# A change to a kernel

A Trainium2 kernel in Tile for eight cores. Each change is traced through the code before it is run; then its result is given, and at the end why.

## The inputs

From the reference program:

~~~python
kernel_name = 'mk_seq_postln_d1_jaxref_r8_b64897'
~~~

The reference program's inputs, by name, type and shape, before any split over the cores:

~~~text
L0_attn_x: bfloat16 [16, 512, 128]
L0_attn_W_disp: bfloat16 [128, 256]
L0_attn_W_val: bfloat16 [128, 128]
L0_attn_rel_pos_emb: bfloat16 [64, 16]
L0_attn_W_strain: bfloat16 [16, 16]
L0_attn_W_pos: bfloat16 [16, 16]
L0_attn_W_bond: bfloat16 [16, 1]
L0_attn_W_dmg: bfloat16 [16, 16]
L0_attn_b_dmg: bfloat16 [16]
L0_attn_W_dmg_out: bfloat16 [16, 1]
L0_attn_b_dmg_out: bfloat16 [1]
L0_attn_W_cproj: bfloat16 [128, 128]
L0_ffn_w1_w: bfloat16 [512, 128]
L0_ffn_w1_s: bfloat16 [512]
L0_ffn_w2_w: bfloat16 [512, 128]
L0_ffn_w2_s: bfloat16 [512]
L0_ffn_h1_w: bfloat16 [512, 512]
L0_ffn_h1_s: bfloat16 [512]
L0_ffn_h2_w: bfloat16 [512, 512]
L0_ffn_h2_s: bfloat16 [512]
L0_ffn_w3_w: bfloat16 [128, 512]
L0_ffn_w3_s: bfloat16 [128]
~~~

## The kernel

This version passes the check below.

~~~python
import numpy as np
import ml_dtypes
import concourse.bass as bass
from concourse import mybir
BF = mybir.dt.bfloat16
F32 = mybir.dt.float32
ACTF = mybir.ActivationFunctionType
OP = mybir.AluOpType
AX = mybir.AxisListType
NB = 2
T = 512
C = 128
NH = 16
HZ = 64
PAD = 64
W = PAD + 256 + 2
NCORE = 8
CHUNKS = [(0, 0, 256), (0, 256, 256), (1, 0, 256), (1, 256, 256)]
NEG = -1.0e30
def input_shard_spec():
    return {"L0_attn_x": (("core_a", "core_b", "hbm"), None, None)}
def _bf(a):
    return np.ascontiguousarray(a.astype(ml_dtypes.bfloat16))
def _window(t, dims, off):
    base = t[:]
    return bass.AP(base.tensor, base.offset + off, [list(base.ap[0])] + [list(d) for d in dims])
def kernel(tc, ins, outs):
    nc = tc.nc
    out = outs[0]
    x_d = ins["L0_attn_x"]
    dve, act, pe, pool, sp = nc.vector, nc.scalar, nc.tensor, nc.gpsimd, nc.sync
    r128 = np.arange(128)
    ident_d = nc.inline_tensor(_bf(np.eye(128)), name="ident_c")
    nident_d = nc.inline_tensor(_bf(-np.eye(128)), name="nident_c")
    bd_d = nc.inline_tensor(_bf((r128[:, None] // 16) == (r128[None, :] // 16)), name="bd_c")
    selrep_d = nc.inline_tensor(_bf((r128[:, None] % 16) == (r128[None, :] % 16)), name="selrep_c")
    j64 = np.arange(64)
    pick = (j64[None, :] % 16 == r128[:, None] % 16) & (j64[None, :] // 32 == (j64[None, :] % 32) // 16)
    pick_d = nc.inline_tensor(_bf(pick), name="pick_c")
    wm = np.zeros((128, 4, 32), np.float32)
    for p in range(2):
        for hf in range(2):
            for r in range(128):
                wm[r, p * 2 + hf, p * 16 + hf * 8 + r // 16] = 1.0
    wmask_d = nc.inline_tensor(_bf(wm.reshape(128, 128)), name="wmask_c")
    mask8 = np.where(np.arange(8)[None, :] >= (r128[:, None] // 16), 0.0, NEG).astype(np.float32)
    mask8_d = nc.inline_tensor(np.ascontiguousarray(mask8), name="mask8_c")
    with (
        tc.sbuf_pool(name="const", bufs=1) as cp,
        tc.sbuf_pool(name="big", bufs=1) as bp,
        tc.sbuf_pool(name="work", bufs=2) as wp,
        tc.tile_pool(name="dram", bufs=2, space=bass.MemoryType.DRAM) as dp,
        tc.psum_pool(name="ps_red", bufs=2) as pr,
        tc.psum_pool(name="ps_pp", bufs=1) as pq,
        tc.psum_pool(name="ps_acc", bufs=1) as pa,
        tc.psum_pool(name="ps_wrk", bufs=3) as pw,
        tc.manual_schedule(),
    ):
        def cload(name, src, shape, dt=BF, eng=sp):
            t = cp.tile(shape, dt, name=name)
            eng.dma_start(out=t[:], in_=src)
            return t
        def rep16(key, inner):
            a = ins[key][:]
            return bass.AP(a.tensor, a.offset, [[0, 8]] + inner)
        xc = [cp.tile([128, n // 128, 128], BF, name=f"xc{i}") for i, (_, _, n) in enumerate(CHUNKS)]
        def load_x(ci):
            b, t0, n = CHUNKS[ci]
            sp.dma_start(out=xc[ci][:], in_=x_d[b, t0:t0 + n].rearrange("(p i) c -> p i c", p=128))
        mhalf = cp.tile([128, 8], F32, name="mhalf")
        dummy = cp.tile([128, 1], F32, name="dummy")
        one = cp.tile([128, 1], F32, name="one")
        pool.memset(one[:], 1.0)
        pool.memset(dummy[:], 0.0)
        pool.memset(mhalf[:], -0.5)
        load_x(0)
        ident = cload("ident", ident_d[:], [128, 128], eng=act)
        act.activation(dummy[:], dummy[:], ACTF.Gelu)
        wdisp = cload("wdisp", ins["L0_attn_W_disp"][:], [128, 256])
        wdmg16 = cload("wdmg16", rep16("L0_attn_W_dmg", [[16, 16], [1, 16]]), [128, 16])
        bdm = cload("bdm", bd_d[:], [128, 128])
        wstr16 = cload("wstr16", rep16("L0_attn_W_strain", [[16, 16], [1, 16]]), [128, 16])
        vecs = cp.tile([128, 4], BF, name="vecs")
        with nc.allow_non_contiguous_dma(reason="tiny"):
            s = ins["L0_attn_W_pos"][:]
            wpos_r = cload("wpos_r", bass.AP(s.tensor, s.offset, [[16, 16], [0, 8], [1, 16]]), [16, 8, 16], eng=act)
            relT = cload("relT", ins["L0_attn_rel_pos_emb"][:].rearrange("j d -> d j"), [16, 64], eng=act)
            sp.dma_start(out=vecs[:, 0:1], in_=rep16("L0_attn_b_dmg", [[1, 16], [1, 1]]))
            nident = cload("nident", nident_d[:], [128, 128])
            sp.dma_start(out=vecs[:, 1:2], in_=rep16("L0_attn_W_bond", [[1, 16], [1, 1]]))
            sp.dma_start(out=vecs[:, 2:3], in_=rep16("L0_attn_W_dmg_out", [[1, 16], [1, 1]]))
            a = ins["L0_attn_b_dmg_out"][:]
            sp.dma_start(out=vecs[0:1, 3:4], in_=bass.AP(a.tensor, a.offset, [[0, 1], [1, 1]]))
        wmask = cload("wmask", wmask_d[:], [128, 128])
        wval = cload("wval", ins["L0_attn_W_val"][:], [128, 128])
        mask8 = cload("mask8", mask8_d[:], [128, 8], F32)
        PLAN = (("w1", 1, 4, 0), ("w2", 1, 4, 4), ("h1", 4, 4, 8), ("h2", 4, 4, 12), ("w3", 4, 1, 16))
        sb = cp.tile([128, 20], BF, name="ffn_sb")
        with nc.allow_non_contiguous_dma(reason="tiny"):
            for nm, ko, mo, o in PLAN:
                sp.dma_start(out=sb[:, o:o + mo], in_=ins[f"L0_ffn_{nm}_s"][:].rearrange("(m p) -> p m", p=128))
        raws = {
            nm: cload(f"raw_{nm}", ins[f"L0_ffn_{nm}_w"][:].rearrange("(m p) k -> p m k", p=128), [128, mo, ko * 128])
            for nm, ko, mo, o in PLAN
        }
        selrep = cload("selrep", selrep_d[:], [128, 128])
        wcp = cp.tile([128, 128], BF, name="wcp")
        wcp_src = ins["L0_attn_W_cproj"][:].rearrange("(h e) c -> e h c", e=8)
        for e in range(8):
            sp.dma_start(out=wcp[16 * e:16 * e + 16, :], in_=wcp_src[e])
        load_x(1)
        pick = cload("pick", pick_d[:], [128, 64])
        for ci in range(2, len(CHUNKS)):
            load_x(ci)
        wdmg = cp.tile([128, 128], BF, name="wdmg")
        wstr = cp.tile([128, 128], BF, name="wstr")
        bdmg = cp.tile([128, 1], F32, name="bdmg")
        P = cp.tile([128, 64], F32, name="P")
        Pn = cp.tile([128, 64], F32, name="Pn")
        g0 = [cp.tile([128, 1], BF, name=f"g0_{i}") for i in range(2)]
        wred = [cp.tile([128, 4, 32], BF, name=f"wred{i}") for i in range(2)]
        ones = cp.tile([1, 128], BF, name="ones")
        brow = cp.tile([1, 256], BF, name="brow")
        wf = cp.tile([128, 2], F32, name="wf")
        ST = [dict() for _ in CHUNKS]
        wT = {}
        def wrk(dt=F32):
            return pw.tile([128, 512], dt, name="wrk")
        def setup(ci):
            b, t0, n = CHUNKS[ci]
            fast = ci == 0
            S = ST[ci]
            nt = n // 128
            AT = [bp.tile([128, 4, W], BF, name=f"AT{q}", bufs=2) for q in range(2)]
            VT = bp.tile([128, W], BF, name="VT", bufs=2)
            VW = bp.tile([128, 8, 256 + 56], BF, name="VW", bufs=2)
            DD = bp.tile([128, 2, 256], BF, name="DD", bufs=2)
            S.update(AT=AT, VT=VT, VW=VW, DD=DD)
            if t0 == 0:
                pool.memset(AT[0][:, :, 0:PAD], 0.0)
            pt = wrk(BF)
            for i in range(nt):
                pe.transpose(pt[:, 128 * i:128 * i + 128], xc[ci][:, i, :], ident[:])
            xT = bp.tile([128, 256], BF, name="xT", bufs=2)
            dve.tensor_copy(
                xT[:, 0:n].rearrange("c (p i) -> c i p", i=nt), pt[:, 0:n].rearrange("c (i p) -> c i p", i=nt)
            )
            yield
            dT = bp.tile([128, 2, 256], BF, name="dT", bufs=2)
            def two_halves(lhs, rhs, dst):
                if fast:
                    for hf in (1, 0):
                        ps = wrk()
                        pe.matmul(ps[:, 0:n], lhs(hf), rhs(hf), start=True, stop=True)
                        if hf:
                            act.activation(dst[:, 1], ps[:, 0:n], ACTF.Copy)
                        else:
                            dve.tensor_copy(dst[:, 0], ps[:, 0:n])
                else:
                    ps = wrk()
                    for hf in range(2):
                        pe.matmul(ps[:, n * hf:n * hf + n], lhs(hf), rhs(hf), start=True, stop=True)
                    dve.tensor_copy(dst, ps[:, 0:2 * n].rearrange("p (a t) -> p a t", a=2))
            two_halves(lambda hf: wdisp[:, 128 * hf:128 * hf + 128], lambda hf: xT[:, 0:n], dT[:, :, 0:n])
            if fast:
                for w16, wt in ((wdmg16, wdmg), (wstr16, wstr)):
                    dve.tensor_tensor(
                        wt[:].rearrange("p (a b) -> p a b", b=16), w16[:].unsqueeze(1).broadcast_to([128, 8, 16]),
                        bdm[:].rearrange("p (a b) -> p a b", b=16), op=OP.mult,
                    )
                dve.tensor_copy(bdmg[:], vecs[:, 0:1])
            yield
            if t0 > 0:
                pool.tensor_copy(AT[0][:, :, 0:PAD], ST[ci - 1]["AT"][0][:, :, CHUNKS[ci - 1][2]:CHUNKS[ci - 1][2] + PAD])
            for br, wt in ((1, wdmg), (0, wstr)):
                dst = AT[0][:, 2 * br:2 * br + 2, PAD:PAD + n]
                two_halves(lambda hf: wt[:], lambda hf: dT[:, hf, 0:n], dst)
                if br == 1:
                    dve.tensor_scalar(DD[:, :, 0:n], dst, bdmg[:], None, op0=OP.subtract)
                    if fast:
                        ppos = wrk()
                        pe.matmul(ppos[:, 0:64], wpos_r[:].rearrange("p a b -> p (a b)"), relT[:], start=True, stop=True)
                        act.activation(Pn[:], ppos[:, 0:64], ACTF.Copy, scale=-1.0)
                else:
                    pool.tensor_copy(AT[1][:, :, 1:1 + PAD + n], AT[0][:, :, 0:PAD + n])
                if not fast:
                    yield
            if fast:
                yield
                dve.tensor_scalar(P[:], Pn[:], -1.0, None, op0=OP.mult)
                dve.tensor_copy(wf[:], vecs[:, 1:3])
                for i, sc in enumerate((P[:, 63:64], bdmg[:])):
                    act.activation(g0[i][:], sc, ACTF.Gelu)
                for i in range(2):
                    dve.tensor_scalar(wred[i][:].rearrange("p a b -> p (a b)"), wmask[:], wf[:, i:i + 1], None, op0=OP.mult)
                pool.memset(ones[:], 1.0)
                dve.tensor_copy(brow[:], vecs[0:1, 3:4].broadcast_to([1, 256]))
                yield
            if t0 == 0:
                pool.memset(VT[:, 0:PAD], 0.0)
            else:
                pool.tensor_copy(VT[:, 0:PAD], ST[ci - 1]["VT"][:, CHUNKS[ci - 1][2]:CHUNKS[ci - 1][2] + PAD])
            ps = wrk()
            pe.matmul(ps[:, 0:n], wval[:], xT[:, 0:n], start=True, stop=True)
            dve.tensor_copy(VT[:, PAD:PAD + n], ps[:, 0:n])
            for l in range(8):
                sp.dma_start(out=VW[16 * l:16 * l + 16, :, 0:n + 56], in_=VT[:, 8 - l:8 - l + n + 56])
            yield
        def ffn_setup():
            sf = cp.tile([128, 20], F32, name="ffn_sf")
            dve.tensor_copy(sf[:, 0:17], sb[:, 0:17])
            for nm, ko, mo, o in PLAN:
                raw = raws[nm]
                for m in range(mo):
                    dve.tensor_scalar(raw[:, m, :], raw[:, m, :], sf[:, o + m:o + m + 1], None, op0=OP.mult)
                yield
                tt = cp.tile([128, ko, mo * 128], BF, name=f"{nm}_T")
                for k in range(ko):
                    pt = wrk(BF)
                    for m in range(mo):
                        pe.transpose(pt[:, 128 * m:128 * m + 128], raw[:, m, 128 * k:128 * k + 128], ident[:])
                    dve.tensor_copy(tt[:, k, :], pt[:, 0:mo * 128])
                    if k % 2 == 1 or k == ko - 1:
                        yield
                wT[nm] = tt
        def keep_warm(k):
            t = pq.tile([128, 2, 512], F32, name="pp")
            for _ in range(k):
                pe.matmul(t[:, 0, :], ident[:], wT["h1"][:, 0, :], start=True, stop=True)
        def geo(ci, g, p):
            b, t0, n = CHUNKS[ci]
            c0 = 8 * g if t0 == 0 else 0
            k0 = 1 if (g == 0 and p == 0) else 0
            return n, c0, n - c0, k0
        TILES = {}
        def pre_pool(s):
            ci, g, p = s
            n, c0, n1, k0 = geo(ci, g, p)
            apt = wp.tile([128, 4, 2, 256], BF, name="apt", bufs=5)
            TILES[s] = dict(apt=apt)
            AT = ST[ci]["AT"]
            for k in range(k0, 4):
                L = 8 * g + 2 * k + p
                src, bias = AT[0][:, 0:2, PAD + c0:PAD + n], Pn[:, 63 - L:64 - L]
                if s == (0, 0, 0) and k > 1:
                    act.activation(apt[:, k, :, 0:n1], src, ACTF.Identity, bias=bias)
                else:
                    eng = dve if s == (0, 0, 0) or (s == (0, 0, 1) and k > 1) else pool
                    eng.tensor_scalar(apt[:, k, :, 0:n1], src, 1.0, bias, op0=OP.mult, op1=OP.add)
        def pre_dve(s):
            ci, g, p = s
            n, c0, n1, k0 = geo(ci, g, p)
            AT, DD, apt = ST[ci]["AT"], ST[ci]["DD"], TILES[s]["apt"]
            pre = wp.tile([128, 6, 2, 256], BF, name="pre", bufs=5)
            TILES[s]["pre"] = pre
            off = PAD + p + c0 - (8 * g + p)
            nd = 2 - k0
            dve.tensor_tensor(
                _window(pre, [[5 * 512, nd], [256, 2], [1, n1]], 5 * 512 * k0),
                _window(AT[p], [[-2, nd], [W, 2], [1, n1]], 2 * W + off - 2 * k0),
                _window(DD, [[0, nd], [256, 2], [1, n1]], c0), op=OP.subtract,
            )
            dve.tensor_tensor(
                pre[:, 1 + k0:5, :, 0:n1],
                _window(AT[p], [[-2, 4 - k0], [W, 2], [1, n1]], off - 2 * k0),
                apt[:, k0:4, :, 0:n1], op=OP.subtract,
            )
        def pre_pe(s):
            ci, g, p = s
            n, c0, n1, k0 = geo(ci, g, p)
            AT, DD = ST[ci]["AT"], ST[ci]["DD"]
            one = n <= 128
            pp = pq.tile([128, 2, 2, 128 if one else 256], F32, name="pp")
            TILES[s]["pp"] = pp
            for j in range(2):
                L = 8 * g + 2 * (2 + j) + p
                pe.matmul(
                    pp[:, j, :, 0:n1], ident[:], AT[0][:, 2:4, PAD + c0 - L:PAD + n - L], start=(j == 0 or not one), stop=False
                )
            for j in range(2):
                pe.matmul(pp[:, j, :, 0:n1], nident[:], DD[:, :, c0:n], start=False, stop=(j == 1 or not one))
        def gelu(s):
            ci, g, p = s
            n, c0, n1, k0 = geo(ci, g, p)
            tl = TILES[s]
            pre = tl["pre"]
            i0, i1 = 2 * k0, 6
            gl = wp.tile([128, 2, 2, 256], BF, name="gl", bufs=3)
            tl["gl"] = gl
            def from_psum():
                act.activation(gl[:, :, :, 0:n1], tl["pp"][:, :, :, 0:n1], ACTF.Gelu)
            if s == (0, 0, 0):
                from_psum()
            act.activation(pre[:, i0:i1, :, 0:n1], pre[:, i0:i1, :, 0:n1], ACTF.Gelu)
            if s != (0, 0, 0):
                from_psum()
        def red(s, from_psum):
            ci, g, p = s
            n, c0, n1, k0 = geo(ci, g, p)
            tl = TILES[s]
            if p == 0 and not from_psum:
                TILES["acc"] = pr.tile([128, 2, 256], F32, name="red")
            acc = tl["acc"] = TILES["acc"]
            if p == 0 and not from_psum:
                pe.matmul(acc[:, 1, 0:n1], ones[:], brow[:, 0:n1], start=True, stop=False)
            for br in (0, 1):
                for hf in range(2):
                    for k in range(4):
                        if (br == 1 and k >= 2) != from_psum:
                            continue
                        if k0 and k == 0:
                            rhs = _window(g0[br], [[0, n1]], 0)
                        elif br == 0:
                            rhs = tl["pre"][:, 1 + k, hf, 0:n1]
                        elif k < 2:
                            rhs = tl["pre"][:, 5 * k, hf, 0:n1]
                        else:
                            rhs = tl["gl"][:, k - 2, hf, 0:n1]
                        pe.matmul(
                            acc[32 * k:32 * k + 32, br, 0:n1], wred[br][:, 2 * p + hf, :], rhs,
                            start=False, stop=(p == 1 and hf == 1 and br == 1),
                            tile_position=(0, 32 * k),
                        )
        def logits(s):
            ci, g, p = s
            n, c0, n1, k0 = geo(ci, g, p)
            acc, lg = TILES[s]["acc"], ST[ci]["lg"]
            first = CHUNKS[ci][1] == 0
            th = wp.tile([128, 256], F32, name="th")
            act.activation(th[:, 0:n1], acc[:, 1, 0:n1], ACTF.Tanh, scale=0.5)
            dve.scalar_tensor_tensor(lg[:, g, c0:n], th[:, 0:n1], -5.0, acc[:, 0, 0:n1], op0=OP.mult, op1=OP.add)
            if first:
                dve.tensor_tensor(lg[:, g, c0:c0 + 8], lg[:, g, c0:c0 + 8], mask8[:], op=OP.add)
        def ln_stats(r, nt):
            st = wp.tile([128, 2, 6], F32, name="st")
            mv = wp.tile([128, 2, 2], F32, name="mv")
            for i in range(nt):
                dve.bn_stats(st[:, i, :], r[:, i, :])
            for i in range(nt):
                dve.bn_aggr(mv[:, i, :], st[:, i, :])
            ve = wp.tile([128, 2], F32, name="ve")
            dve.tensor_scalar(ve[:, 0:nt], mv[:, 0:nt, 1], 1e-5, None, op0=OP.add)
            rs = wp.tile([128, 2], F32, name="rs")
            pool.tensor_tensor(rs[:, 0:nt], ve[:, 0:nt], mhalf[:, 0:nt], op=OP.pow)
            return mv, rs
        def ln_apply(eng, r, nt, mv, rs, y):
            for i in range(nt):
                eng.tensor_scalar(y[:, i, :], r[:, i, :], mv[:, i, 0:1], rs[:, i:i + 1], op0=OP.subtract, op1=OP.mult)
        def maxes(ci):
            b, t0, n = CHUNKS[ci]
            nt = n // 128
            S = ST[ci]
            lg = S["lg"]
            m1 = wp.tile([128, 256], BF, name="m1")
            if "rm" in S:
                dve.tensor_tensor(m1[:, 0:n], S["rm"][:, 0:n], lg[:, 7, 0:n], op=OP.max)
            else:
                m4 = wp.tile([128, 4, 256], BF, name="m4")
                dve.tensor_tensor(m4[:, :, 0:n], lg[:, 0:4, 0:n], lg[:, 4:8, 0:n], op=OP.max)
                if n > 128:
                    yield
                m2 = wp.tile([128, 2, 256], BF, name="m2")
                dve.tensor_tensor(m2[:, :, 0:n], m4[:, 0:2, 0:n], m4[:, 2:4, 0:n], op=OP.max)
                dve.tensor_tensor(m1[:, 0:n], m2[:, 0, 0:n], m2[:, 1, 0:n], op=OP.max)
                yield
            pt = wrk(BF)
            for i in range(nt):
                pe.transpose(pt[:, 128 * i:128 * i + 128], m1[:, 128 * i:128 * i + 128], ident[:])
            mt = wp.tile([128, 2, 16], BF, name="mt")
            dve.tensor_reduce(
                mt[:, 0:nt, :], pt[:, 0:n].rearrange("p (i l h) -> p i h l", l=8, h=16), axis=AX.X, op=OP.max
            )
            mr = wp.tile([128, 2, 8, 16], BF, name="mr")
            dve.tensor_copy(mr[:, 0:nt], mt[:, 0:nt, :].unsqueeze(2).broadcast_to([128, nt, 8, 16]))
            yield
            pm = wrk(BF)
            for i in range(nt):
                pe.transpose(pm[:, 128 * i:128 * i + 128], mr[:, i].rearrange("p l h -> p (l h)"), ident[:])
            S["pm"] = pm
        def running_max(ci):
            n = CHUNKS[ci][2]
            S = ST[ci]
            lg = S["lg"]
            m3 = wp.tile([128, 3, 256], BF, name="m3")
            dve.tensor_tensor(m3[:, :, 0:n], lg[:, 0:3, 0:n], lg[:, 3:6, 0:n], op=OP.max)
            rm = S["rm"] = wp.tile([128, 256], BF, name="rm")
            dve.tensor_tensor(rm[:, 0:n], m3[:, 0, 0:n], m3[:, 1, 0:n], op=OP.max)
            dve.tensor_tensor(rm[:, 0:n], rm[:, 0:n], m3[:, 2, 0:n], op=OP.max)
            dve.tensor_tensor(rm[:, 0:n], rm[:, 0:n], lg[:, 6, 0:n], op=OP.max)
        def esub(ci, ga, gb):
            n = CHUNKS[ci][2]
            S = ST[ci]
            dve.tensor_tensor(
                S["E"][:, ga:gb, :], S["lg"][:, ga:gb, 0:n],
                S["pm"][:, 0:n].unsqueeze(1).broadcast_to([128, gb - ga, n]), op=OP.subtract,
            )
        def sums(ci):
            n = CHUNKS[ci][2]
            S = ST[ci]
            sm = wrk()
            for g in range(8):
                pe.matmul(sm[:, 0:n], selrep[:], S["E"][:, g, :], start=(g == 0), stop=(g == 7))
            S["sm"] = sm
        def weigh(eng, ci, g):
            n = CHUNKS[ci][2]
            S = ST[ci]
            prod = wp.tile([128, 8, n], BF, name="prod", bufs=4)
            eng.tensor_tensor(
                prod[:], S["E"][:, g, :].unsqueeze(1).broadcast_to([128, 8, n]),
                S["VW"][:, :, 56 - 8 * g:56 - 8 * g + n], op=OP.mult,
            )
            return prod
        def add_up(av, ci, g, prod, first=0, last=7):
            n = CHUNKS[ci][2]
            for e2 in range(2):
                for k in range(4):
                    pe.matmul(
                        av[32 * k:32 * k + 32, 0:n], pick[:, 32 * e2:32 * e2 + 32], prod[:, 2 * k + e2, :],
                        start=(g == first and e2 == 0), stop=(g == last and e2 == 1), tile_position=(0, 32 * k),
                    )
        def soft_bulk(ci):
            b, t0, n = CHUNKS[ci]
            S = ST[ci]
            yield from maxes(ci)
            E = S["E"] = wp.tile([128, 8, n], BF, name="E")
            esub(ci, 0, 4)
            if n > 128:
                yield
            esub(ci, 4, 8)
            yield 1
            act.activation(E[:], E[:], ACTF.Exp)
            yield
            sums(ci)
            yield
            rcp = wp.tile([128, 256], F32, name="rcp")
            dve.reciprocal(rcp[:, 0:n], S["sm"][:, 0:n])
            av = pa.tile([128, 512], F32, name="av")
            rushed = ci == len(CHUNKS) - 2
            order = [[j] for j in range(8)] if rushed else [[0], [1], [2, 3], [4], [5, 6], [7]]
            waiting = []
            for grp in order:
                waiting.append([(g, weigh(dve, ci, g)) for g in grp])
                if len(waiting) > (2 if rushed else 1):
                    for g, prod in waiting.pop(0):
                        add_up(av, ci, g, prod)
                yield
            for grp in waiting:
                for g, prod in grp:
                    add_up(av, ci, g, prod)
                yield
            at = S["at"] = wp.tile([128, 256], BF, name="at")
            dve.tensor_tensor(at[:, 0:n], av[:, 0:n], rcp[:, 0:n], op=OP.mult)
            yield
        def soft_last(ci):
            b, t0, n = CHUNKS[ci]
            S = ST[ci]
            ng = 512 // n
            act.activation(dummy[:], one[:], ACTF.Ln)
            for _ in maxes(ci):
                keep_warm(1)
            keep_warm(4)
            E = S["E"] = wp.tile([128, 8, n], BF, name="E")
            for j in range(0, 8, ng):
                esub(ci, j, j + ng)
                act.activation(E[:, j:j + ng], E[:, j:j + ng], ACTF.Exp)
            sm = wrk()
            for g in range(8):
                pe.matmul(sm[:, 0:n], selrep[:], E[:, g, :], start=(g == 0), stop=(g == 7))
            rcp = wp.tile([128, 256], F32, name="rcp")
            act.activation(rcp[:, 0:n], sm[:, 0:n], ACTF.Ln)
            act.activation(rcp[:, 0:n], rcp[:, 0:n], ACTF.Exp, scale=-1.0)
            act.activation(dummy[:], dummy[:], ACTF.Gelu)
            av = pa.tile([128, 512], F32, name="av")
            slow = [(g, weigh(pool, ci, g)) for g in (0, 1)]
            for g in range(2, 8):
                add_up(av, ci, g, weigh(dve, ci, g), first=2, last=1)
                if g < 7:
                    keep_warm(1)
            for g, prod in slow:
                add_up(av, ci, g, prod, first=2, last=1)
            at = S["at"] = wp.tile([128, 256], BF, name="at")
            dve.tensor_tensor(at[:, 0:n], av[:, 0:n], rcp[:, 0:n], op=OP.mult)
        def ffn(ci, tiles, y, alt=False):
            b, t0, n_all = CHUNKS[ci]
            nt_all = n_all // 128
            nt = len(tiles)
            n = nt * 128
            last = ci == len(CHUNKS) - 1
            at = ST[ci]["at"]
            i0 = tiles[0]
            tag = "b" if alt else ""
            mk = (lambda dt=F32: pr.tile([128, 512], dt, name="red")) if alt else wrk
            cpj = mk()
            atv = at[:, 0:n_all].rearrange("c (p i) -> c i p", i=nt_all)
            for i in range(nt):
                pe.matmul(cpj[:, 128 * i:128 * i + 128], atv[:, i0 + i, :], wcp[:], start=True, stop=True)
            r1 = wp.tile([128, 2, 128], F32, name="rr")
            dve.tensor_tensor(
                r1[:, 0:nt, :], cpj[:, 0:n].rearrange("p (i c) -> p i c", c=128), xc[ci][:, i0:i0 + nt, :], op=OP.add,
            )
            mv, rs = ln_stats(r1, nt)
            if alt:
                keep_warm(5)
            yield
            x1 = wp.tile([128, 2, 128], F32, name="x1")
            x1b = wp.tile([128, 2, 128], BF, name="x1b")
            ln_apply(dve, r1, nt, mv, rs, x1b)
            ln_apply(pool, r1, nt, mv, rs, x1)
            yield
            pt = mk(BF)
            for i in range(nt):
                pe.transpose(pt[:, 128 * i:128 * i + 128], x1b[:, i, :], ident[:])
            x1T = wp.tile([128, 256], BF, name="x1T")
            dve.tensor_copy(x1T[:, 0:n], pt[:, 0:n])
            yield
            gm = 512 // n
            w = 512
            h = wp.tile([128, 4, n], BF, name="h_a" + tag)
            for m0 in range(0, 4, gm):
                p1, p2 = mk(), mk()
                for pp, nm in ((p1, "w1"), (p2, "w2")):
                    for j in range(gm):
                        m = m0 + j
                        pe.matmul(pp[:, n * j:n * j + n], wT[nm][:, 0, 128 * m:128 * m + 128], x1T[:, 0:n], start=True, stop=True)
                if alt:
                    keep_warm(5)
                yield 1
                t1 = wp.tile([128, 512], F32, name="t1")
                act.activation(t1[:], p1[:], ACTF.Tanh, scale=0.5)
                dve.scalar_tensor_tensor(t1[:], t1[:], 1.0, p1[:], op0=OP.add, op1=OP.mult)
                dve.scalar_tensor_tensor(
                    h[:, m0:m0 + gm, :], t1[:].rearrange("p (j t) -> p j t", t=n), 0.5,
                    p2[:].rearrange("p (j t) -> p j t", t=n), op0=OP.mult, op1=OP.mult,
                )
            yield
            for nm, dst in (("h1", "h_b"), ("h2", "h_c")):
                h2 = wp.tile([128, 4, n], BF, name=dst + tag)
                pss = []
                for m0 in range(0, 4, gm):
                    ps = mk()
                    pss.append(ps)
                    for j in range(gm):
                        m = m0 + j
                        for k in range(4):
                            pe.matmul(ps[:, n * j:n * j + n], wT[nm][:, k, 128 * m:128 * m + 128], h[:, k, :], start=(k == 0), stop=(k == 3))
                yield 1
                for m0, ps in zip(range(0, 4, gm), pss):
                    act.activation(h2[:, m0:m0 + gm, :], ps[:].rearrange("p (j t) -> p j t", t=n), ACTF.Gelu)
                h = h2
                yield
            p3 = mk()
            for i in range(nt):
                for k in range(4):
                    pe.matmul(p3[:, 128 * i:128 * i + 128], h[:, k, 128 * i:128 * i + 128], wT["w3"][:, k, :], start=(k == 0), stop=(k == 3))
            r2 = wp.tile([128, 2, 128], F32, name="rr")
            dve.tensor_tensor(r2[:, 0:nt, :], p3[:, 0:n].rearrange("p (i c) -> p i c", c=128), x1[:, 0:nt, :], op=OP.add)
            mv, rs = ln_stats(r2, nt)
            yield
            ln_apply(dve, r2, nt, mv, rs, y[:, 128 * i0:128 * i0 + n].rearrange("p (i c) -> p i c", c=128))
        def new_y(ci):
            return cp.tile([128, CHUNKS[ci][2]], BF, name=f"y{ci}")
        def publish(ci, y):
            b, t0, n = CHUNKS[ci]
            nt = n // 128
            every = bp.tile([128, NCORE, nt * 128], BF, name="every", bufs=2)
            with tc.collective(replica_groups=[list(range(NCORE))], shared_outs=[every[:]], sems=1) as cc:
                (recv,) = cc.sems
                cc.remote_dma_broadcast_einops(every[:], y[:], remote_sem=recv, repeat="R p f -> S p R f")
                cc.wait_inc(recv, 16, acquire=[every[:]])
            ST[ci]["every"] = every
            yield
            if nt == 2:
                ov = out[:].rearrange("(r z) (m p i) c -> z m p r (i c)", z=NB, p=128, i=2)[b, t0 // 256]
            else:
                ov = out[:].rearrange("(r z) (m p) c -> z m p r c", z=NB, p=128)[b, t0 // 128]
            sp.dma_start(out=ov, in_=every[:])
            yield
        def post(ci):
            yield from soft_bulk(ci)
            y = new_y(ci)
            yield from ffn(ci, list(range(CHUNKS[ci][2] // 128)), y)
            yield from publish(ci, y)
        slots = [(ci, g, p) for ci in range(len(CHUNKS)) for g in range(8) for p in range(2)]
        NS = len(slots)
        bg = []
        def step(k=1, newest_first=False):
            for gen in (list(bg)[::-1] if newest_first else list(bg)):
                for _ in range(k):
                    try:
                        if next(gen):
                            break
                    except StopIteration:
                        bg.remove(gen)
                        break
        first_setup = setup(0)
        for _ in range(3):
            next(first_setup)
        pre_pool(slots[0])
        pre_dve(slots[0])
        pre_pe(slots[0])
        next(first_setup)
        for i in range(1, 3):
            pre_pool(slots[i])
            pre_dve(slots[i])
        pre_pool(slots[3])
        bg.append(first_setup)
        for i, s in enumerate(slots):
            ci, g, p = s
            if (g, p) == (0, 0):
                lg = ST[ci]["lg"] = bp.tile([128, 8, CHUNKS[ci][2]], F32, name="lg", bufs=2)
                if CHUNKS[ci][1] == 0:
                    pool.memset(lg[:, :, 0:64], NEG)
                if ci == 0:
                    bg.append(ffn_setup())
            if (g, p) == ((1, 0) if ci == 0 else (2, 0)) and ci + 1 < len(CHUNKS):
                bg.append(setup(ci + 1))
            if i + 4 < NS:
                pre_pool(slots[i + 4])
            if i + 3 < NS:
                pre_dve(slots[i + 3])
            gelu(s)
            if p == 0 and i > 0:
                prev = slots[i - 1]
                logits(prev)
                if prev[0] != ci:
                    bg.append(post(prev[0]))
            red(s, False)
            if i + 1 < NS:
                pre_pe(slots[i + 1])
            red(s, True)
            if ci == len(CHUNKS) - 1 and (g, p) == (7, 1):
                running_max(ci)
            step(2 if ci == len(CHUNKS) - 1 else 1)
        logits(slots[-1])
        keep_warm(4)
        soft_last(len(CHUNKS) - 1)
        while bg:
            step(1)
        ci = len(CHUNKS) - 1
        y = new_y(ci)
        streams = [ffn(ci, [0], y), ffn(ci, [1], y, alt=True)]
        while streams:
            for gen in list(streams):
                try:
                    next(gen)
                except StopIteration:
                    streams.remove(gen)
        for _ in publish(ci, y):
            pass
~~~

## The check

Each version is built for the chip and then run in the instruction-level simulator with its race detector on. The run must end, and the outputs must be finite and agree with the reference within bounds. A version can fail by a data race, a semaphore race, a deadlock, NaN or inf, wrong values, a read of memory that it has not written, or a refusal by the build. The simulator fills memory that was never written with NaN and refuses most reads of bytes that still belong to an earlier tile. Tile gives a tile its slot at its first write; tiles of one tag take their slots in the order in which the code first writes them, while other ready work may be reordered; a deadlock over slots is found when the kernel is built.

## Change 1, to the kernel above

~~~diff
--- before.py
+++ after.py
@@ -73,6 +73,8 @@
         pool.memset(one[:], 1.0)
         pool.memset(dummy[:], 0.0)
         pool.memset(mhalf[:], -0.5)
+        euler = cp.tile([128, 1], F32, name="euler")
+        pool.memset(euler[:], float(np.e))
         load_x(0)
         ident = cload("ident", ident_d[:], [128, 128], eng=act)
         act.activation(dummy[:], dummy[:], ACTF.Gelu)
@@ -427,9 +429,10 @@
             if n > 128:
                 yield
             esub(ci, 4, 8)
-            yield 1
-            act.activation(E[:], E[:], ACTF.Exp)
-            yield
+            for i in (0, 2, 4, 6):
+                if True:
+                    pool.tensor_tensor(E[:, i:i + 2], euler[:].unsqueeze(2).broadcast_to([128, 2, n]), E[:, i:i + 2], op=OP.pow)
+                    yield
             sums(ci)
             yield
             rcp = wp.tile([128, 256], F32, name="rcp")
~~~

### Trace

1. The hunks.
   - Hunk 1: new SBUF tile `euler`, `[128, 1]` F32, in pool `cp`, filled by `pool.memset` with 2.71828.
   - Hunk 2 (`soft_bulk`): one `act.activation(E, Exp)` with `yield 1` before it and `yield` after becomes four `pool.tensor_tensor(... op=OP.pow)` on `E[:, i:i+2]`, i = 0, 2, 4, 6, each followed by a plain `yield`. It touches tag `E`, and the interleaving of all `bg` generators.

2. Is `euler` written before use? `pool.memset(euler[:], float(np.e))` covers all 128 rows in the prologue; the first pow comes in `post(0)`, slot 20. The tile has its own name in a bufs=1 pool, so it is never rotated away. Growth is a few bytes. Closed.

3. Are the operands legal? `euler[:].unsqueeze(2)` is `[128, 1, 1]`, broadcast to `[128, 2, n]` with n = 256. `E[:, i:i+2]` is `[128, 2, 256]`, and the output is the same slice. All are SBUF; the Trainium skill bars GPSIMD from PSUM, and `pm` and `sm` are not operands here. `OP.pow` on this engine already appears in `ln_stats`, there with F32 throughout. Here in0 is F32 and in1 BF; the Trainium skill states no rule against mixed input types for this op, so a small doubt about the build remains. All four slices cover groups 0..7.

4. Values: base is e, exponent is `lg - pm`, so the result is exp of it. Is the operand order right? in0 is `euler`, in1 is `E`, and `ln_stats` computes `ve ** mhalf` with in0 as base. Masked entries are about -1e30 (or -2e30), finite in bf16, and e to that power is 0, with no NaN. The float32 error of e is about 3e-8 relative, far below bf16 rounding. Every row keeps its maximum near 1, so `rcp` is finite. Closed.

5. Ordering: `esub` writes E on DVE, pow rewrites it on Pool, PE reads it in `sums`, DVE in `weigh`. All are tracked accesses of one tile. The Trainium skill warns that consecutive Pool instructions do not synchronise the eight cores; each pow reads and writes its own partitions in place and its groups differ from the previous pow's, so no core reads another's output. Two Pool neighbours, `pre_pool` and the memsets, touch other tiles.

6. Does the changed yield count overfill `wrk` (bufs=3)? For a non-rushed post the new yields are: 4 holds `pm`; 5 to 8 pows; 9 holds `sm`; 10 to 15 groups; 16 leftover; 17 `at`; 18 to 20 FFN start; 21 and 22 each hold p1, p2; 24 and 26 hold two `pss`; 28 p3; 29, 30 publish.
   - Single stepping in chunk 2: post(0) does k+16 while post(1) does k. Slot 36: `pm` is held, post(0) #21 takes two (three live), then post(1) #5 releases `pm` before `setup(3)` takes its `pt`. Slot 40: post(1) #9 holds `sm`; slot 41: post(0) #26 takes two (three live), then #10 runs the reciprocal. `setup(3)` uses its five trips in slots 36 to 40, each taking tiles consumed at once; at slots 37 and 39 that makes three live.
   - Never a fourth.

7. Chunk 3 with `step(2)`: post(1) has done 16, post(2) starts. Slot 48: #17, #18 and #1, #2. Slot 49: #19, #20 and #3, #4 (`pm`). Slot 50: #21 takes two (three live) and breaks; post(2) #5 frees `pm`. Slot 52: #23, #24 hold two, post(2) #9 takes `sm` (three), #10 frees it. Slot 55: post(1) reaches #30. Post(2), rushed, reaches `at` at #20 in slot 57, p1/p2 in slots 59 and 60, `pss` in 61 and 62, p3 (#31) in 63. `soft_last` then starts with no `wrk` held. Closed.

8. `av` (bufs=1): post(1) reads its last at #17 in slot 48, before post(2) first writes at about slot 53; post(2) finishes in slot 57, before `soft_last`. `E` (bufs=2) and `prod` (bufs=4) likewise have their older readers done.

9. `VW` (bufs=2): the DMAs for chunk 2 are issued in slot 24, while `weigh` of chunk 0 reads until #15, slot 30. Is that a cycle? Only the SP queue waits; the pows need E from DVE, and the Pool memset of VT(2) needs VT(0), freed long before. The chunk 3 DMAs (slot 40) wait for #15 of post(1), slot 46, which may delay the output DMA of post(0), slot 45; `weigh` does not depend on that output. No cycle.

10. Collectives: publish(0) comes at slot 44 and publish(1) at slot 55, after the pows of post(1) (36 to 39) and post(2) (50, 51). No pow sits behind an unmatched wait, and every core runs the same order.

11. Weighing: no fault was found. The riskiest access is the mixed-dtype pow in place on E; it is closed for values by `op=OP.pow` with `euler` as base, and for slots by `esub(ci, 4, 8)` freeing `pm` before `setup(3)` needs a bank. A refusal of the mixed operands is the residual risk. The forecast is a pass.

Verdict before the run: it passes the check (chance of passing: 82 in 100).

### Result

The version passed the check.

## Why change 1 passed

A near version deadlocked:

~~~text
concourse.bass_interp.DeadlockException: Deadlock detected!
Tile wrk_1942 (needed by I-1943, InstMatmult from kernel.py::145) is waiting for a slot of tag 'wrk' (without tag= or offset=, a tile's tag is its name) of pool 'ps_wrk' (bufs=3); all of that tag's slots are held by wrk_1882, wrk_1930, wrk_1931.
If the tiles on a line above must be live at the same time, raise bufs= for their tag or give some of them another tag.
Core 0, ins I-1944, InstMatmult from kernel.py::145 deadlocked waiting for instruction I-1943, InstMatmult from kernel.py::145 to start in instruction I-1944
[cut]
~~~

From that version to this one:

~~~diff
--- before.py
+++ after.py
@@ -426,7 +426,10 @@
             yield from maxes(ci)
             E = S["E"] = wp.tile([128, 8, n], BF, name="E")
-            for j in (0, 4):
-                esub(ci, j, j + 4)
-                for i in (j, j + 2):
+            esub(ci, 0, 4)
+            if n > 128:
+                yield
+            esub(ci, 4, 8)
+            for i in (0, 2, 4, 6):
+                if True:
                     pool.tensor_tensor(E[:, i:i + 2], euler[:].unsqueeze(2).broadcast_to([128, 2, n]), E[:, i:i + 2], op=OP.pow)
                     yield
~~~

The version holds because `pm` is given back one trip earlier. Tag `wrk` has bufs=3. In slot 36 post(0) is at #21, where it holds a fresh `p1, p2` pair; post(1) is at #5; then `setup(3)` makes its first trip and takes `pt`. Here #5 begins with `esub(ci, 4, 8)`, the last reader of `pm`, so the live set is `p1`, `p2`, `pt`.

In the near version #4 and #5 each end after a pow of the first half, and the second `esub` comes only at #6. Post(0) there is also at its second `p1, p2` pair in slot 36, so `pt` is a fourth tile. The message fits: `wrk_1942` is waiting for a slot and is needed by the first of the two matmults of `kernel.py::145`, which by count is `pe.transpose(pt[:, 128 * i:128 * i + 128], xc[ci][:, i, :], ident[:])` in `setup`. By the trip count the three tiles live there, and so the holders `wrk_1882`, `wrk_1930` and `wrk_1931`, are `pm`, `p1`, `p2`.

The wait cannot end: the later `esub` and the `scalar_tensor_tensor` readers of `p1, p2` stand on DVE behind the `xT` copy that needs `pt`. The rule of three slots is in the code and the message; the written order on VectorE is kept by `tc.manual_schedule()` in the code.

The trace in hindsight. The forecast was right. Step 6 decided it: it places post(0) #21, post(1) #5 and the first trip of `setup(3)` in slot 36 and sees `pm` released first. Recounted, its trips hold, as do slots 48 to 63 in step 7 and slots 20, 24, 30, 40, 44, 45 and 46 elsewhere.

Step 4 has one false aside, "(or -2e30)": `logits` overwrites `lg[:, g, c0:n]` before `mask8` is added once, and the memset columns below `c0` are not masked again, so masked entries stay near -1e30. The conclusion stands.

The pass settles step 3's doubt that the build might refuse F32 base with BF exponent for the checker; no run on a chip is shown.

To carry over. When a generator interleaved with others gains yields, list for each trip which PSUM tiles are still unread, and add up every generator's live tiles in the slot where a new one starts. Put the last reader of a held tile before the added yields.
